# A change to a kernel

A Trainium2 kernel in Tile for eight cores. Each change is traced through the code before it is run; then its result is given, and at the end why.

## The inputs

From the reference program:

~~~python
kernel_name = 'mk_metaformer_d1_conv_nchw128_r2_260359'
_drawn_inputs = setup_float32
def setup_float32(seed: int=0):
    np.random.seed(seed)
    _w = jnp.asarray
    def _rec_inputs():
        import jax
        import jax.numpy as jnp
        _gk = jax.random.key(0)
        x = -0.0001636 + 1 * jax.random.normal(jax.random.fold_in(_gk, 1), (16, 64, 112, 112), jnp.float32)
        return x
    x = _rec_inputs()
    def _L0_conv_setup():
        import jax, jax.numpy as jnp
        import numpy as np
        key = jax.random.key(0)
        k1, k2, k3 = jax.random.split(key, 3)
        B, C, H, W = (16, 64, 112, 112)
        x = jax.random.normal(k1, (B, C, H, W), dtype=jnp.float32)
        fan_in = 2 * 3 * 3
        bound = 1.0 / np.sqrt(fan_in)
        conv_w = jax.random.uniform(k2, (1, 2, 3, 3), jnp.float32, -bound, bound)
        conv_b = jax.random.uniform(k3, (1,), jnp.float32, -bound, bound)
        return {'x': x, 'conv_w': conv_w, 'conv_b': conv_b}
    _L0_conv_all = _L0_conv_setup()
    _L0_conv_in = {k: v for k, v in _L0_conv_all.items() if k in ('conv_w', 'conv_b')}
    del _L0_conv_all
    def _L0_ffn_setup():
        import jax, jax.numpy as jnp
        import numpy as np
        B, N, D, C, E, K = (8, 4096, 64, 64, 8, 2)
        key = jax.random.key(0)
        k0, k1, k2 = jax.random.split(key, 3)
        x = jax.random.normal(k0, (B, N, D), dtype=jnp.float32)
        router_w = jax.random.normal(k1, (D, E), dtype=jnp.float32) * 0.05
        router_b = jnp.zeros((E,), dtype=jnp.float32)
        expert_w = jax.random.normal(k2, (E, D, C), dtype=jnp.float32) * (1.0 / np.sqrt(D))
        expert_b = jnp.zeros((E, C), dtype=jnp.float32)
        return {'x': x, 'router_w': router_w, 'router_b': router_b, 'expert_w': expert_w, 'expert_b': expert_b}
    _L0_ffn_all = _L0_ffn_setup()
    _L0_ffn_in = {k: v for k, v in _L0_ffn_all.items() if k in ('router_w', 'router_b', 'expert_w', 'expert_b')}
    del _L0_ffn_all
    return {'x': x, 'L0_conv_conv_w': _L0_conv_in['conv_w'], 'L0_conv_conv_b': _L0_conv_in['conv_b'], 'L0_ffn_router_w': _L0_ffn_in['router_w'], 'L0_ffn_router_b': _L0_ffn_in['router_b'], 'L0_ffn_expert_w': _L0_ffn_in['expert_w'], 'L0_ffn_expert_b': _L0_ffn_in['expert_b']}
def setup_float32(seed=0):
    import zlib
    import numpy as np
    out = dict(_drawn_inputs(seed))
    spreads = {'L0_ffn_router_b': (0.0, 0.1), 'L0_ffn_expert_b': (0.0, 0.1)}
    factors = {}
    for name, (base, spread) in spreads.items():
        noise = np.random.default_rng([zlib.crc32(name.encode()), seed]).standard_normal(out[name].shape)
        drawn = base * np.exp(spread * noise) if base else spread * noise
        out[name] = jnp.asarray(drawn.astype(out[name].dtype))
    for name, factor in factors.items():
        out[name] = (out[name] * factor).astype(out[name].dtype)
    return out
def setup_inputs():
    return {k: jnp.asarray(v).astype(jnp.bfloat16) for k, v in setup_float32(0).items()}
~~~

## The kernel

This version passes the check below.

~~~python
from concourse import bass, mybir
from concourse.libnrt import PhysicalAddress, get_dma_mask_from_physical, logical_to_physical_core_id
from concourse.kernels.custom_comms.operand import DstId, remote_transfer
from concourse.masks import make_identity
BF = mybir.dt.bfloat16
F32 = mybir.dt.float32
ALU = mybir.AluOpType
ACTF = mybir.ActivationFunctionType
AX = mybir.AxisListType
W = 112
H = 112
STAT = [(0, 8), (8, 24), (24, 56), (56, 88), (88, 112)]
ROUTE = [(0, 7), (7, 23), (23, 55), (55, 87), (87, 112)]
BOUNDS = [0, 7] + list(range(15, 104, 8)) + [108, 112]
SEND = [0, 7] + list(range(15, 104, 8)) + [108, 112]
SLOTS = 4
MAXS = 8
LN_EXP_SET = 6
def input_shard_spec():
    return {"x": (("core_a", "core_b", "hbm"), None, None, None)}
def merge(*parts):
    order = []
    for k, (steps, lo, hi) in enumerate(parts):
        for i, f in enumerate(steps):
            order.append((lo + (hi - lo) * (i + 0.5) / len(steps), k, i, f))
    for _, _, _, f in sorted(order, key=lambda t: t[:3]):
        f()
def kernel(tc, ins, outs):
    nc = tc.nc
    x, out = ins["x"], outs[0]
    xv = x.rearrange("b c h w -> (b c) (h w)")
    ov = out.rearrange("(r b) c h w -> r (b c) (h w)", b=2)
    cw, cb = ins["L0_conv_conv_w"], ins["L0_conv_conv_b"]
    wr, br = ins["L0_ffn_router_w"], ins["L0_ffn_router_b"]
    ew, eb = ins["L0_ffn_expert_w"], ins["L0_ffn_expert_b"]
    PS = bass.MemoryType.PSUM
    with tc.sbuf_pool(name="keep", bufs=1) as kp, \
         tc.sbuf_pool(name="yp", bufs=4) as yp, tc.sbuf_pool(name="zp", bufs=6) as zp, \
         tc.sbuf_pool(name="sp", bufs=2) as sp, tc.sbuf_pool(name="rt", bufs=1) as rt, \
         tc.tile_pool(name="pA", bufs=1, space=PS) as pA, tc.tile_pool(name="pM", bufs=2, space=PS) as pM, \
         tc.tile_pool(name="pQ", bufs=3, space=PS) as pQ, tc.tile_pool(name="pacc", bufs=2, space=PS) as pacc:
        xp = kp.tile([128, H * W], BF, name="xp")
        xd = kp.tile([128, 2, H * W], BF, name="xd")
        slots = [kp.tile([128, 7, MAXS * W], BF, name=f"slot{i}") for i in range(SLOTS)]
        rhsA = kp.tile([128, 18], BF, name="rhsA")
        wraw = kp.tile([128, 4, 64], BF, name="wraw")
        cwb = kp.tile([W, 9], BF, name="cwb")
        cbb = kp.tile([W, 1], BF, name="cbb")
        brb = kp.tile([W, 8], BF, name="brb")
        bsel = kp.tile([72, 4, 128], BF, name="bsel")
        one = kp.tile([1, 64], BF, name="one")
        nc.vector.memset(rhsA[:], 0.0)
        nc.vector.memset(rhsA[0:64, 8:9], 1.0 / 64)
        nc.vector.memset(rhsA[64:128, 17:18], 1.0 / 64)
        nc.vector.memset(one[:], 1.0)
        def load_p(a, b):
            nc.sync.dma_start(out=xp[:, a * W:b * W], in_=xv[:, a * W:b * W])
        def load_d(a, b):
            for i in range(2):
                for d in range(2):
                    nc.sync.dma_start(out=xd[64 * d:64 * d + 64, i, a * W:b * W], in_=xv[64 * i:64 * i + 64, a * W:b * W])
        ebx = kp.tile([18, 128], BF, name="ebx")
        nc.vector.memset(ebx[:], 0.0)
        nc.scalar.add_instruction(mybir.InstLoadActFuncSet(name=nc.get_next_instruction_name(), act_func_set_id=LN_EXP_SET, ins=[], outs=[]))
        ident = kp.tile([128, 128], BF, name="ident")
        make_identity(nc, ident[:])
        load_p(0, 8)
        nc.sync.dma_start(out=cwb[:], in_=cw[0, 0].rearrange("a b -> (a b)").unsqueeze(0).broadcast_to([W, 9]))
        nc.sync.dma_start(out=rhsA[0:64, 0:8], in_=wr[:, :])
        nc.sync.dma_start(out=rhsA[64:128, 9:17], in_=wr[:, :])
        load_p(8, 16)
        nc.sync.dma_start(out=cbb[:], in_=cb[:].unsqueeze(0).broadcast_to([W, 1]))
        nc.sync.dma_start(out=brb[:], in_=br[:].unsqueeze(0).broadcast_to([W, 8]))
        load_p(16, 24)
        nc.sync.dma_start(out=wraw[:], in_=ew.rearrange("(p t) d c -> (t d) p c", t=2))
        load_p(24, 48)
        for b in range(2):
            nc.sync.dma_start(out=ebx[9 * b:9 * b + 8, 64 * b:64 * b + 64], in_=eb[:, :])
            nc.sync.dma_start(out=ebx[9 * b + 8:9 * b + 9, 64 * b:64 * b + 64], in_=one[:])
        load_d(0, 16)
        load_p(48, 80)
        load_d(16, 48)
        load_p(80, 112)
        load_d(48, 80)
        load_d(80, 112)
        diag = kp.tile([W, 3, W], BF, name="diag")
        nc.gpsimd.memset(diag[:], 0.0)
        for j in range(3):
            nc.gpsimd.affine_select(out=diag[:, j, :], in_=diag[:, j, :], compare_op=ALU.not_equal, fill=1.0,
                                    base=1 - j, pattern=[[-1, W]], channel_multiplier=1)
        sh = kp.tile([18, 126], BF, name="sh")
        nc.gpsimd.memset(sh[:], 0.0)
        nc.gpsimd.affine_select(out=sh[:], in_=sh[:], compare_op=ALU.not_equal, fill=1.0,
                                base=54, pattern=[[-1, 126]], channel_multiplier=1)
        rhsQ = kp.tile([128, 2], BF, name="rhsQ")
        nc.vector.memset(rhsQ[:], 0.0)
        nc.vector.memset(rhsQ[0:64, 0:1], 1.0 / 64)
        nc.vector.memset(rhsQ[64:128, 1:2], 1.0 / 64)
        eps6 = kp.tile([W, 1], F32, name="eps6")
        eps5 = kp.tile([W, 1], F32, name="eps5")
        one1 = kp.tile([W, 1], F32, name="one1")
        nc.vector.memset(eps6[:], 1e-6)
        nc.vector.memset(eps5[:], 1e-5)
        nc.vector.memset(one1[:], 1.0)
        ones = kp.tile([64, W], BF, name="ones")
        nc.vector.memset(ones[:], 1.0)
        wc = kp.tile([128, 4, 64], BF, name="wc")
        sE = kp.tile([W, 8], F32, name="sE")
        brf = kp.tile([W, 8], F32, name="brf")
        cbf = kp.tile([W, 1], F32, name="cbf")
        band = kp.tile([W, 3, W], BF, name="band")
        XT = kp.tile([W, 224, 64], BF, name="XT")
        GA = kp.tile([W, 224], BF, name="GA")
        LG = kp.tile([W, 224, 9], F32, name="LG")
        SS = kp.tile([W, 224], F32, name="SS")
        MX = kp.tile([W, 224], F32, name="MX")
        VAR = kp.tile([W, 224], F32, name="VAR")
        LN = kp.tile([W, 224], F32, name="LN")
        PM = kp.tile([W, 228], BF, name="PM")
        QA = kp.tile([W, 224, 8], BF, name="QA")
        BW = kp.tile([W, 224, 9], BF, name="BW")
        nc.vector.memset(PM[:, 0:2], 0.0)
        nc.vector.memset(PM[:, 226:228], 0.0)
        def constants1():
            t1 = pM.tile([128, 512], F32, name="misc")
            nc.tensor.matmul(t1[0:W, 0:8], ones[:], rhsA[0:64, 0:8], start=True, stop=True)
            nc.scalar.copy(sE[:], t1[0:W, 0:8])
            order = kp.tile([W, 8], F32, name="order")
            for e in range(8):
                nc.gpsimd.memset(order[:, e:e + 1], -e * 2.0 ** -22)
            nc.gpsimd.tensor_tensor(brf[:], order[:], brb[:], ALU.add)
            nc.vector.tensor_copy(cbf[:], cbb[:])
            tmp = zp.tile([128, 8 * W], BF, name="z")[0:W, 0:3 * W].rearrange("p (a w) -> p a w", a=3)
            taps = cwb[:].rearrange("p (a j) -> p a j", j=3)
            for j in range(3):
                dst = tmp if j else band[:]
                nc.vector.tensor_tensor(dst, diag[:, j, :].unsqueeze(1).broadcast_to([W, 3, W]), taps[:, :, j:j + 1].broadcast_to([W, 3, W]), ALU.mult)
                if j:
                    nc.vector.tensor_tensor(band[:], band[:], tmp, ALU.add)
        def constants2():
            p2 = kp.tile([128, 128], BF, name="p2")
            nc.vector.tensor_copy(p2[:], ident[:])
            for d in range(2):
                blk = p2[64 * d:64 * d + 64, 64 * d:64 * d + 64]
                nc.vector.tensor_scalar(blk, blk, -1.0 / 64, None, ALU.add)
            t0 = pM.tile([128, 512], F32, name="misc")
            nc.tensor.matmul(t0[:, 0:256], p2[:], wraw[:].rearrange("p a c -> p (a c)"), start=True, stop=True)
            nc.vector.tensor_copy(wc[:].rearrange("p a c -> p (a c)"), t0[:, 0:256])
            t2 = pM.tile([128, 512], F32, name="misc")
            for j in range(4):
                nc.tensor.matmul(t2[0:72, 128 * j:128 * j + 128], sh[:, 54 - 18 * j:126 - 18 * j], ebx[:], start=True, stop=True)
            nc.scalar.copy(bsel[:].rearrange("p j c -> p (j c)"), t2[0:72, :])
        def stageA(g):
            steps = []
            for r0 in range(STAT[g][0], STAT[g][1], 8):
                st = {}
                def sq(r0=r0, st=st):
                    st["sq"] = sp.tile([128, 8 * W], BF, name="sq")
                    v = xp[:, r0 * W:(r0 + 8) * W]
                    if g < 2:
                        nc.vector.tensor_tensor(st["sq"][:], v, v, ALU.mult)
                    else:
                        nc.scalar.square(st["sq"][:], v)
                def tr(r0=r0, st=st):
                    early = g < 2
                    if early:
                        xT = pQ.tile([128, 1024], BF, name="qb")[0:W, :]
                    else:
                        xT = pA.tile([W, 8 * 128], BF, name="xT")[:]
                    for i in range(8):
                        nc.tensor.transpose(xT[:, 128 * i:128 * i + 128], xp[:, (r0 + i) * W:(r0 + i + 1) * W], ident[:])
                    nc.scalar.copy(XT[:, 2 * r0:2 * r0 + 16, :].rearrange("p n c -> p (n c)"), xT)
                def tree(r0=r0):
                    lo = max(STAT[g][0], r0 - 8)
                    n0, n = 2 * lo, 2 * (r0 + 8 - lo)
                    u = sp.tile([W, 32, 32], BF, name="u")[:, 0:n, :]
                    nc.vector.tensor_tensor(u, XT[:, n0:n0 + n, 0:32], XT[:, n0:n0 + n, 32:64], ALU.max)
                    nc.vector.tensor_tensor(u[:, :, 0:16], u[:, :, 0:16], u[:, :, 16:32], ALU.max)
                    nc.vector.tensor_tensor(u[:, :, 0:8], u[:, :, 0:8], u[:, :, 8:16], ALU.max)
                    nc.vector.tensor_reduce(MX[:, n0:n0 + n], u[:, :, 0:8], AX.X, ALU.max)
                def lg(r0=r0, st=st):
                    t = pM.tile([128, 512], F32, name="misc")[0:W, 0:160].rearrange("p (r e) -> p r e", e=20)
                    for i in range(8):
                        nc.tensor.matmul(t[:, i, 0:18], xp[:, (r0 + i) * W:(r0 + i + 1) * W], rhsA[:], start=True, stop=True)
                    for i in range(8):
                        nc.tensor.matmul(t[:, i, 18:20], st["sq"][:, i * W:(i + 1) * W], rhsQ[:], start=True, stop=True)
                    nc.scalar.copy(LG[:, 2 * r0:2 * r0 + 16, :].rearrange("p (r b) e -> p r (b e)", b=2), t[:, :, 0:18])
                    nc.scalar.copy(SS[:, 2 * r0:2 * r0 + 16].rearrange("p (r b) -> p r b", b=2), t[:, :, 18:20])
                steps += [sq, tr, lg]
                if (r0 - STAT[g][0]) % 16 == 8 or r0 + 8 == STAT[g][1]:
                    steps.append(tree)
            return steps
        def route(g):
            s0, s1 = 2 * STAT[g][0], 2 * STAT[g][1]
            n0, n1 = 2 * ROUTE[g][0], 2 * ROUTE[g][1]
            n = n1 - n0
            NM = 66
            st = {}
            m = LG[:, n0:n1, 8]
            def new(name):
                return rt.tile([W, NM], F32, name=name)[:, 0:n]
            def b8(ap):
                return ap.unsqueeze(2).broadcast_to([W, n, 8])
            k = s1 - s0
            ms, vs = LG[:, s0:s1, 8], VAR[:, s0:s1]
            def var():
                t = rt.tile([W, 64], F32, name="t0")[:, 0:k]
                nc.vector.tensor_tensor(t, ms, ms, ALU.mult)
                nc.vector.tensor_tensor(vs, SS[:, s0:s1], t, ALU.subtract)
                nc.vector.tensor_scalar(vs, vs, 0.0, None, ALU.max)
                nc.scalar.activation(LN[:, s0:s1], vs, ACTF.Ln, bias=eps6[:])
                st["r"] = rt.tile([W, 64], F32, name="t1")[:, 0:k]
                nc.scalar.activation(st["r"], LN[:, s0:s1], ACTF.Exp, scale=-0.5)
            def lgc():
                lc = st["lc"] = rt.tile([W, NM, 8], F32, name="lc")[:, 0:n, :]
                nc.gpsimd.tensor_tensor(lc, m.unsqueeze(2).broadcast_to([W, n, 8]), sE[:].unsqueeze(1).broadcast_to([W, n, 8]), ALU.mult)
                nc.gpsimd.tensor_tensor(lc, LG[:, n0:n1, 0:8], lc, ALU.subtract)
            def pooled():
                u = rt.tile([W, 64], F32, name="t2")[:, 0:k]
                nc.vector.tensor_tensor(u, MX[:, s0:s1], ms, ALU.subtract)
                nc.vector.tensor_tensor(PM[:, s0 + 2:s1 + 2], u, st["r"], ALU.mult)
            def conv():
                c = st["c"] = pM.tile([128, 512], F32, name="misc")
                for a in range(3):
                    nc.tensor.matmul(c[0:W, 0:n], band[:, a, :], PM[:, n0 + 2 * a:n1 + 2 * a], start=a == 0, stop=a == 2)
                y = st["y"] = new("y")
                nc.vector.tensor_scalar(y, c[0:W, 0:n], cbf[:, 0:1], -80.0, ALU.add, ALU.max)
                nc.scalar.activation(y, y, ACTF.Exp, scale=-1.0)
                nc.scalar.activation(y, y, ACTF.Ln, bias=one1[:])
            def sig():
                y = st["y"]
                nc.vector.scalar_tensor_tensor(y, LN[:, n0:n1], 0.5, y, ALU.mult, ALU.add)
                nc.scalar.activation(y, y, ACTF.Exp, scale=-1.0)
            def gate():
                y = st["y"]
                a, t = new("a"), new("t3")
                st["g"] = a
                st["t"] = t
                nc.vector.tensor_scalar(a, y, 1.0, None, ALU.add)
                nc.vector.tensor_tensor(t, a, a, ALU.mult)
                nc.vector.tensor_tensor(t, t, VAR[:, n0:n1], ALU.mult)
                nc.scalar.activation(t, t, ACTF.Ln, bias=eps5[:])
                nc.scalar.activation(t, t, ACTF.Exp, scale=-0.5)
                nc.vector.tensor_scalar(GA[:, n0:n1], y, 1.0, None, ALU.add)
                nc.vector.scalar_tensor_tensor(BW[:, n0:n1, 8], m, -1.0, y, ALU.mult, ALU.mult)
                for q in range(n0, n1, 32):
                    e = min(q + 32, n1)
                    nc.gpsimd.tensor_tensor(XT[:, q:e, :], XT[:, q:e, :], GA[:, q:e].unsqueeze(2).broadcast_to([W, e - q, 64]), ALU.mult)
            def logits():
                lc = st["lc"]
                nc.vector.tensor_tensor(st["g"], st["g"], st["t"], ALU.mult)
                nc.vector.tensor_tensor(lc, lc, b8(st["g"]), ALU.mult)
                nc.vector.tensor_tensor(lc, lc, brf[:].unsqueeze(1).broadcast_to([W, n, 8]), ALU.add)
            def top1():
                lc = st["lc"]
                m1 = new("m1")
                nc.vector.tensor_reduce(m1, lc, AX.X, ALU.max)
                nc.vector.tensor_tensor(lc, lc, b8(m1), ALU.subtract)
                ed = st["ed"] = rt.tile([W, NM, 8], F32, name="ed")[:, 0:n, :]
                nc.scalar.activation(ed, lc, ACTF.Exp)
            def top2():
                lc, ed = st["lc"], st["ed"]
                nc.vector.scalar_tensor_tensor(lc, lc, 0.0, ed, ALU.is_ge, ALU.subtract)
                e2, p1 = new("e2"), new("p1")
                st["e2"], st["p1"] = e2, p1
                nc.vector.tensor_reduce(e2, lc, AX.X, ALU.min)
                nc.vector.tensor_scalar(e2, e2, -1.0, None, ALU.mult)
                nc.scalar.activation(p1, e2, ACTF.Ln, bias=one1[:])
                nc.scalar.activation(p1, p1, ACTF.Exp, scale=-1.0)
            def pick():
                lc, ed = st["lc"], st["ed"]
                nc.vector.tensor_tensor(lc, ed, b8(st["e2"]), ALU.is_ge)
                nc.vector.tensor_tensor(lc, lc, ed, ALU.mult)
            def weigh():
                lc, p1 = st["lc"], st["p1"]
                pg = new("m1")
                nc.vector.tensor_tensor(pg, p1, st["g"], ALU.mult)
                nc.vector.tensor_tensor(QA[:, n0:n1, 0:8], lc, b8(pg), ALU.mult)
                nc.vector.tensor_tensor(BW[:, n0:n1, 0:8], lc, b8(p1), ALU.mult)
            return [var, lgc, pooled, conv, sig, gate, logits, top1, top2, pick, weigh]
        ytile = {}
        chunks = {}
        class Chunk:
            def __init__(self, k):
                self.r0, self.r1 = BOUNDS[k], BOUNDS[k + 1]
                self.nr = self.r1 - self.r0
                self.nh = (self.nr + 3) // 4
                self.hb = [self.r0 + (self.nr * i + self.nh - 1) // self.nh for i in range(self.nh + 1)]
                self.sg = max(i for i in range(len(SEND)) if SEND[i] <= self.r0)
                self.z = {}
            def spread(self, p):
                for b in range(2):
                    qb = pQ.tile([128, 1024], BF, name="qb")
                    for i in range(self.nr):
                        for d in range(2):
                            nc.tensor.transpose(qb[64 * d:64 * d + 64, i * W:(i + 1) * W],
                                                QA[:, 2 * (self.r0 + i) + b, 2 * p + d:2 * p + d + 1].broadcast_to([W, 64]),
                                                ident[0:W, 0:W])
                    n = self.nr * W
                    z = zp.tile([128, 8 * W], BF, name="z")
                    nc.vector.tensor_tensor(z[:, 0:n], xd[:, b, self.r0 * W:self.r1 * W], qb[:, 0:n], ALU.mult)
                    self.z[p, b] = z
            def bias(self):
                bp = pM.tile([128, 1024], BF, name="misc")
                self.bs = sp.tile([72, 2 * W], BF, name="bws")
                for h in range(self.nh):
                    q = 18 * (self.hb[h + 1] - self.hb[h])
                    nc.tensor.transpose(bp[0:q, h * W:(h + 1) * W],
                                        BW[:, 2 * self.hb[h]:2 * self.hb[h + 1], :].rearrange("p n e -> p (n e)"), ident[0:W, 0:W])
                    nc.scalar.copy(self.bs[0:q, h * W:(h + 1) * W], bp[0:q, h * W:(h + 1) * W])
            def resid(self):
                self.acc = [pacc.tile([128, 4 * W], F32, name="acc") for _ in range(self.nh)]
                for h in range(self.nh):
                    a, k = self.acc[h], self.hb[h + 1] - self.hb[h]
                    for j in range(k):
                        r = self.hb[h] + j
                        nc.tensor.matmul(a[:, j * W:(j + 1) * W], XT[:, 2 * r:2 * r + 2, :].rearrange("p n c -> p (n c)"), ident[0:W, 0:W],
                                         start=j == 0, stop=False, skip_group_check=True)
                    for j in range(k):
                        nc.tensor.matmul(a[:, j * W:(j + 1) * W], bsel[0:18 * k, j, :], self.bs[0:18 * k, h * W:(h + 1) * W],
                                         start=False, stop=False, skip_group_check=True)
            def main(self, p):
                for h in range(self.nh):
                    a, n = self.acc[h], (self.hb[h + 1] - self.hb[h]) * W
                    o = (self.hb[h] - self.r0) * W
                    for b in range(2):
                        nc.tensor.matmul(a[64 * b:64 * b + 64, 0:n], wc[:, p, :], self.z[p, b][:, o:o + n],
                                         start=False, stop=p == 3, skip_group_check=True)
                    if p == 3:
                        if self.sg not in ytile:
                            ytile[self.sg] = yp.tile([128, MAXS * W], BF, name="yt")
                        c = (self.hb[h] - SEND[self.sg]) * W
                        nc.scalar.copy(ytile[self.sg][:, c:c + n], a[:, 0:n])
                if p == 3 and self.r1 in SEND:
                    send(self.sg)
        NB = len(BOUNDS) - 1
        def stageB(g):
            steps = []
            for k in range(NB):
                if not (ROUTE[g][0] <= BOUNDS[k] < ROUTE[g][1]):
                    continue
                c = chunks[k] = Chunk(k)
                steps.append(lambda c=c: c.spread(0))
                if k == 0:
                    steps.append(c.bias)
                else:
                    steps.append(lambda k=k: chunks[k - 1].main(3))
                if k and BOUNDS[k] == ROUTE[g][0]:
                    steps.append(c.bias)
                steps.append(lambda c=c: c.spread(1))
                def mid(k=k, c=c, g=g):
                    c.resid()
                    if k + 1 < NB and BOUNDS[k + 1] < ROUTE[g][1]:
                        chunks[k + 1].bias()
                steps.append(mid)
                steps.append(lambda c=c: c.main(0))
                for p in (2, 3):
                    steps.append(lambda c=c, p=p: c.spread(p))
                    steps.append(lambda c=c, p=p: c.main(p - 1))
                if k == NB - 1:
                    steps.append(lambda c=c: c.main(3))
            return steps
        def send(sg):
            cols = slice(SEND[sg] * W, SEND[sg + 1] * W)
            T = (SEND[sg + 1] - SEND[sg]) * W
            yt = ytile[sg]
            slot = slots[sg % SLOTS][:, :, 0:T]
            with tc.collective(replica_groups=[list(range(8))], shared_outs=[slot], sems=1, alternate_barrier_sems=True) as cc:
                (recv,) = cc.sems
                for arm in tc.SwitchCoreId([mybir.EngineType.Pool]):
                    rank = arm.logical % 8
                    if rank == 0:
                        cc.wait_entry_barrier(synchronizes=[slot])
                        cc.wait_inc(recv, 7 * 8, acquire=[slot])
                    else:
                        dst = logical_to_physical_core_id(arm.logical % 128 - rank, arm.node_id_4, trn_type="TRN2")
                        mask = get_dma_mask_from_physical(arm.pa.phys, dst)
                        eng = [e for e in range(16) if mask >> e & 1][:8]
                        pa = PhysicalAddress.from_phys(dst)
                        cc.remote_dma_fused([remote_transfer(
                            dst_ids=[DstId(rid=pa.rid, pnc=pa.pnc)], dma_engine_mask=sum(1 << e for e in eng),
                            remote_sem=recv.sem, src=yt[:, 0:T], dst=slot[:, rank - 1, :])])
            for arm in tc.SwitchCoreId([mybir.EngineType.SP]):
                if arm.logical % 8 == 0:
                    nc.sync.dma_start(out=ov[0][:, cols], in_=yt[:, 0:T])
                    nc.sync.dma_start(out=ov[1:8, :, cols].rearrange("r p t -> p r t"), in_=slot)
        E = mybir.EngineType
        with tc.manual_schedule(engines={E.PE, E.Activation, E.DVE, E.Pool}):
            sq0, tr0, lg0, tree0 = stageA(0)
            a1, a2 = stageA(1), stageA(2)
            var, lgc, pooled, conv, sig, gate, logits, top1, top2, pick, weigh = route(0)
            sq0()
            tr0()
            lg0()
            constants1()
            tree0()
            var()
            lgc()
            a1[0]()
            pooled()
            a1[1]()
            conv()
            a1[2]()
            sig()
            gate()
            a1[3]()
            logits()
            top1()
            a1[4]()
            top2()
            a1[5]()
            pick()
            weigh()
            constants2()
            a1[6]()
            merge((route(1), 0, 1.2), (stageB(0), 0, 1), (a2[0:7], 0, 1))
            merge((a2[7:], 0, 0.3), (stageB(1), 0, 1), (route(2), 0.35, 0.95))
            merge((stageA(3), 0, 0.45), (stageB(2), 0, 1), (route(3), 0.5, 0.9))
            merge((stageA(4), 0, 0.45), (stageB(3), 0, 1), (route(4), 0.5, 0.9))
            merge((stageB(4), 0, 1))
~~~

## The check

Each version is built for the chip and then run in the instruction-level simulator with its race detector on. The run must end, and the outputs must be finite and agree with the reference within bounds. A version can fail by a data race, a semaphore race, a deadlock, NaN or inf, wrong values, a read of memory that it has not written, or a refusal by the build. The simulator fills memory that was never written with NaN and refuses most reads of bytes that still belong to an earlier tile. Tile gives a tile its slot at its first write; tiles of one tag take their slots in the order in which the code first writes them, while other ready work may be reordered; a deadlock over slots is found when the kernel is built.

## Change 1, to the kernel above

~~~diff
--- before.py
+++ after.py
@@ -9,8 +9,8 @@
 AX = mybir.AxisListType
 W = 112
 H = 112
-STAT = [(0, 8), (8, 24), (24, 56), (56, 88), (88, 112)]
-ROUTE = [(0, 7), (7, 23), (23, 55), (55, 87), (87, 112)]
+STAT = [(0, 16), (16, 48), (48, 80), (80, 112)]
+ROUTE = [(0, 15), (15, 47), (47, 79), (79, 112)]
 BOUNDS = [0, 7] + list(range(15, 104, 8)) + [108, 112]
 SEND = [0, 7] + list(range(15, 104, 8)) + [108, 112]
 SLOTS = 4
@@ -71,15 +71,16 @@
         load_p(8, 16)
         nc.sync.dma_start(out=cbb[:], in_=cb[:].unsqueeze(0).broadcast_to([W, 1]))
         nc.sync.dma_start(out=brb[:], in_=br[:].unsqueeze(0).broadcast_to([W, 8]))
-        load_p(16, 24)
+        load_p(16, 32)
         nc.sync.dma_start(out=wraw[:], in_=ew.rearrange("(p t) d c -> (t d) p c", t=2))
-        load_p(24, 48)
         for b in range(2):
             nc.sync.dma_start(out=ebx[9 * b:9 * b + 8, 64 * b:64 * b + 64], in_=eb[:, :])
             nc.sync.dma_start(out=ebx[9 * b + 8:9 * b + 9, 64 * b:64 * b + 64], in_=one[:])
+        load_p(32, 48)
         load_d(0, 16)
+        load_d(16, 32)
         load_p(48, 80)
-        load_d(16, 48)
+        load_d(32, 48)
         load_p(80, 112)
         load_d(48, 80)
         load_d(80, 112)
@@ -386,12 +387,17 @@
                     nc.sync.dma_start(out=ov[1:8, :, cols].rearrange("r p t -> p r t"), in_=slot)
         E = mybir.EngineType
         with tc.manual_schedule(engines={E.PE, E.Activation, E.DVE, E.Pool}):
-            sq0, tr0, lg0, tree0 = stageA(0)
-            a1, a2 = stageA(1), stageA(2)
+            sq0, tr0, lg0, sq1, tr1, lg1, tree0 = stageA(0)
+            a1 = stageA(1)
+            a2 = stageA(2)
+            a3 = stageA(3)
             var, lgc, pooled, conv, sig, gate, logits, top1, top2, pick, weigh = route(0)
             sq0()
             tr0()
+            sq1()
             lg0()
+            tr1()
+            lg1()
             constants1()
             tree0()
             var()
@@ -405,16 +411,18 @@
             gate()
             a1[3]()
             logits()
+            a1[4]()
             top1()
-            a1[4]()
+            a1[5]()
             top2()
-            a1[5]()
+            a1[7]()
             pick()
+            a1[8]()
             weigh()
+            a1[9]()
             constants2()
-            a1[6]()
-            merge((route(1), 0, 1.2), (stageB(0), 0, 1), (a2[0:7], 0, 1))
-            merge((a2[7:], 0, 0.3), (stageB(1), 0, 1), (route(2), 0.35, 0.95))
-            merge((stageA(3), 0, 0.45), (stageB(2), 0, 1), (route(3), 0.5, 0.9))
-            merge((stageA(4), 0, 0.45), (stageB(3), 0, 1), (route(4), 0.5, 0.9))
-            merge((stageB(4), 0, 1))
+        merge((a1[6:7] + a1[10:], 0, 1))
+        merge((route(1), 0, 0.8), (stageB(0), 0, 1), (a2[:7], 0.6, 1))
+        merge((a2[7:], 0, 0.2), (stageB(1), 0, 1), (route(2), 0.2, 0.7), (a3, 0.6, 0.99))
+        merge((stageB(2), 0, 1), (route(3), 0.1, 0.6))
+        merge((stageB(3), 0, 1))
~~~

### Trace

1. Hunks in order.
 - `STAT`/`ROUTE`: five groups become four. This alters the ranges of XT, LG, SS, MX, VAR, LN, PM, QA, BW and the `rt` widths.
 - Loads: `load_p(16,24)`, `load_p(24,48)` become `(16,32)`, `(32,48)`; `load_d(16,48)` is split at 32.
 - Prologue: `stageA(0)` unpacks to seven steps, and `sq1, tr1, lg1` touch tags `sq`, `qb`, `misc`.
 - Middle: `a1` steps are redistributed, with `a1[6]` and `a1[10:]` deferred.
 - Merges: rewritten, and indented one level less, so they stand outside `tc.manual_schedule`.

2. Load coverage. xp is covered by 0-8, 8-16, 16-32, 32-48, 48-80, 80-112. xd is covered by 0-16, 16-32, 32-48, 48-80, 80-112, in both `i` and both `d`. All loads precede every read in the code, so no byte is left unwritten.

3. Step counts. For `stageA(0)`, r0 = 0 gives sq, tr, lg; at r0 = 8, `(8-0)%16 == 8` adds tree. The total is 7, matching the unpacking.
 `stageA(1)` has r0 = 16, 24, 32, 40, with trees after 24 and 40. The indices are 0-2 (16), 3-5 (24), 6 tree, 7-9 (32), 10-12 (40), 13 tree. The calls run 0-5 and 7-9, then `a1[6:7] + a1[10:]` gives 6, 10, 11, 12, 13: each once. `a2[:7]` and `a2[7:]` split 14 steps, and `a3` is used whole.

4. Widths. k = s1-s0 is 32, 64, 64, 64 against `rt.tile([W, 64])`. n is 30, 64, 64, and 2*(112-79) = 66 against `NM = 66`. The last fits exactly. In `tree`, a pair of blocks gives n = 32 against u's 32. The conv output is 66 F32 columns of a 512-column bank. All fit, and no pool grows.

5. Are the conv halos in PM written? `pooled` writes s0+2..s1+2; conv reads n0..n1+4.
 - Route 0 reads 0..34: 0..2 from the memset, 2..34 from its own pooled.
 - Route 1 reads 30..98, with writes to 98.
 - Route 2 reads 94..162, with writes to 162.
 - Route 3 reads 158..228: writes to 226, and `PM[:, 226:228]` is zeroed.
 LN and VAR for route 1 start at 30; 30..32 come from route 0's `var` over 0..32. MX is read over `s0:s1` alone. The halo question closes on `PM[:, s0 + 2:s1 + 2]`.

6. Does the in-place gate scale XT before a tree reads it raw? Route 0's gate covers XT 0..30, after `tree0()` read 0..32. Tree `a1[6]` starts at `max(16, 16)`, columns 32..64, untouched by route 0. Route 1's gate covers 30..94 and comes in the merge after the whole of a1. Columns 30 and 31 are scaled once, by route 1.
 In the second stageB merge, the last `a2[7:]` step sits at 0.2*6.5/7 = 0.186, and route 2's first at 0.2+0.5*0.5/11 = 0.223. Thus stage A(2) is complete before route 2. a3 ends before 0.99 of that merge, and route 3 is in the next. No tree sees scaled data.

7. Chunks. BOUNDS is 0, 7, 15, ..., 103, 108, 112, so NB = 15. Groups begin at 0, 15, 47, 79, all members.
 - stageB(0) has k = 0, 1 and needs QA 0..30, written by `weigh()` in the prologue.
 - stageB(1) has k = 2..5, after all of route 1.
 - stageB(2) has k = 6..9, after route 2.
 - stageB(3) has k = 10..14, after route 3 (its merge position ends at 0.6 of the previous merge).
 At k = 2, `main(3)` of chunk 1 and then `c.bias` run, since `BOUNDS[k] == ROUTE[g][0]`. `mid` of chunk 1 skips the bias since 15 < 15 is false. Every chunk gets one bias before its resid.

8. Slots in code order.
 - `sq` has 2: sq0, sq1 live together, freed by lg0, lg1; a third comes only at a1[0].
 - `qb` has 3, each emptied in its own step.
 - `misc` has 2, each emptied in its step.
 - `z` has 6: the peak is the previous p=3 pair with the p=0 pair, or the p=0 and p=1 pairs, so 4. The `tmp` of `constants1` is finished by then.
 - `acc` has 2: `resid` of k takes up to 2 after `main(3)` of k-1 evacuated them.
 - `bws` has 2: `resid` of k comes before the bias of k+1.
 - `rt` has 1: each route is whole before the next, and `m1` is reused only after top1's subtract.
 For these tags code order therefore always completes within the slots.

9. Can leaving `manual_schedule` create a slot deadlock? Outside it, ready work may be reordered, but first writes within a tag keep code order. The oldest unfinished instruction then waits only on slots of older tiles, whose last uses are, by step 8, older still. No cycle forms.

10. Can reordering break PSUM accumulation? `resid` uses `start=j == 0` on columns 0..W, while j = 1..3 write other columns of the same bank with `start=False`. The Trainium skill's PSUM page says a `first_mm` clears the bank's bits over the written quadrants; if j = 1 ran before j = 0, j = 1 would add to stale data and the later bias matmul would overwrite.
 Tile tracks dependencies at bank level, and two TensorE instructions on one bank get queue order. The j = 0 write is also the tile's first write, which takes the slot. Its XT columns lie no later than those of j = 1, and gate scales XT in ascending chunks. The order j = 0 first is thus kept, resting on that bank-level queue order. `main` overlaps resid columns, so it follows. The `lg` and `t2` matmuls are single-shot with `start=True`, and conv accumulates over the same columns, which is ordered.

11. PSUM total: pA 1, pM 2, pQ 3, pacc 2 = 8 banks. `early = g < 2` now routes rows 0..48 through `qb`, and its 1024 BF16 fill one 2 KiB bank. `nc.scalar.copy` reads PSUM legally, and GpSimd touches only SBUF operands in `lgc` and `gate`. No new operand form appears.

12. Collectives. `send` now runs outside the manual block. SEND is unchanged, and its order stays 0..14 in code. Slot `sg % SLOTS` is reused after four sends, with the SP read of `slot` tracked by Tile. Could rank 0's Pool wait block work that peers need? Peers' sends need their own compute and rank 0's ready signal, and that needs older slot reads. All cores share one schedule. The internals of `tc.collective` are not printed, so its barrier-semaphore behaviour under free scheduling stays a residual doubt.

13. Weighing. No read precedes its write, widths meet their limits exactly, and slots suffice. The riskiest new thing is free scheduling of the `resid` accumulation, closed by bank-level queue order on TensorE together with `start=j == 0` as first write; next is the collectives outside the manual block. The version is expected to pass.

Verdict before the run: it passes the check (chance of passing: 73 in 100).

### Result

The version passed the check.

## Why change 1 passed

A near version read memory that it had not written, or went out of bounds:

~~~text
concourse.bass_interp.WorkerFailure: Worker process crashed during simulation: 1 (exit code 1), 2 (exit code 1), 3 (exit code 1), 4 (exit code 1), 5 (exit code 1), 6 (exit code 1), 7 (exit code 1), 8 (exit code 1)
Worker 1 raised RuntimeError: Attempt to read data for sbuf tensor LG_217 (id: 35) accessed memory that's partially uninitialized
(The other workers' errors are in this exception's `raised`, and on stderr.)
~~~

From that version to this one:

~~~diff
--- before.py
+++ after.py
@@ -422,6 +422,7 @@
             a1[9]()
             constants2()
-        merge((a1[6:7] + a1[10:], 0, 0.1), (route(1), 0, 0.8), (stageB(0), 0, 1), (a2[:7], 0.6, 1))
-        merge((a2[7:], 0, 0.2), (stageB(1), 0, 1), (route(2), 0.2, 0.7), (a3, 0.6, 1))
+        merge((a1[6:7] + a1[10:], 0, 1))
+        merge((route(1), 0, 0.8), (stageB(0), 0, 1), (a2[:7], 0.6, 1))
+        merge((a2[7:], 0, 0.2), (stageB(1), 0, 1), (route(2), 0.2, 0.7), (a3, 0.6, 0.99))
         merge((stageB(2), 0, 1), (route(3), 0.1, 0.6))
         merge((stageB(3), 0, 1))
~~~

The tight spot is the order of stage A's writes against `var`. `route(1)` starts with `ms`, which is `LG[:, 32:96, 8]`. Columns 80 to 96 come from rows 40 to 47, written by `a1[12]` (their `lg`).

This version runs `merge((a1[6:7] + a1[10:], 0, 1))` alone, ahead of the merge that holds `route(1)`, so every `LG` column precedes its read in the code. The deciding rule comes from the code: `merge` sorts by position and calls each step at once. Tile then keeps a read behind a write that was traced earlier; it cannot order a read behind a write traced later.

The near version put the five steps in `(…, 0, 0.1)` beside `(route(1), 0, 0.8)`. They sat at 0.01, 0.03, 0.05, 0.07, 0.09, and `var` at 0.8*0.5/11 = 0.036. So `var` was called after the `sq` of row 40 but before its `tr` and `lg`. The message names `LG_217` as partially uninitialized; it does not name the reader, but the only `LG` read of those columns called before their `lg` is `nc.vector.tensor_tensor(t, ms, ms, ALU.mult)`. The next step, `lgc`, at 0.109, came after that `lg`.

The starting kernel called all of `a1` before any merge. The other edit, `a3` ending at 0.99, keeps `a3` ahead of `route(3)` either way, since that is in the next merge.

The trace in hindsight. The forecast was right. The deciding fact stands in step 6, "comes in the merge after the whole of a1", but only for `XT` and the trees. No step names the `LG` and `SS` columns 80 to 96 that `var` reads, so the closest risk was closed only in passing.

Step 10's closing, "resting on that bank-level queue order", rests partly on a guess: queue order follows the emitted order, and the printed lines do not show that scheduling keeps j = 0 first. Step 9 leans on the first-write order that the check states, and step 12 on unprinted collective internals. Where step 12's "rank 0's Pool wait" means `cc.wait_inc`, its premise is off: that call, as written here, only declares the count and itself holds no engine; later accesses to `slot` wait for it.

The pass settles for the simulator that the slots, the accumulation and the sends outside the manual block held. It settles nothing about the chip.

To carry over. When stage steps are redistributed among fractional merges, compute each step's position and check that every producer of a range, here the last `lg`, is called before the first reader of that range, here `var`.
